# A change to a kernel

A Trainium2 kernel in raw Bass. Each change is traced through the code before it is run; then its result is given, and at the end why.

## The inputs

From the reference program:

~~~python
kernel_name = 'mk_seq_preln_d2_jaxref_r8_c53f82'
~~~

The reference program's inputs, by name, type and shape:

~~~text
L0_attn_x: float32 [2, 1024, 256]
L0_attn_Wq: float32 [256, 256]
L0_attn_Wk: float32 [256, 256]
L0_attn_Wv: float32 [256, 256]
L0_attn_Wo: float32 [256, 256]
L0_ffn_weight: float32 [256, 256]
L0_ffn_gamma: float32 [256]
L0_ffn_beta: float32 [256]
L0_ffn_ln_weight: float32 [256]
L0_ffn_ln_bias: float32 [256]
L1_attn_W_Q: float32 [16, 256, 128]
L1_attn_W_K: float32 [16, 256, 128]
L1_attn_W_V: float32 [16, 256, 128]
L1_attn_W_O: float32 [16, 128, 256]
L1_attn_b_Q: float32 [16, 128]
L1_attn_b_K: float32 [16, 128]
L1_attn_b_V: float32 [16, 128]
L1_attn_b_O: float32 [256]
L1_ffn_gate_weight: float32 [64, 256]
L1_ffn_Wg: float32 [64, 176, 256]
L1_ffn_Wu: float32 [64, 176, 256]
L1_ffn_Wd: float32 [64, 256, 176]
L1_ffn_Sg: float32 [352, 256]
L1_ffn_Su: float32 [352, 256]
L1_ffn_Sd: float32 [256, 352]
~~~

## The kernel

This version passes the check below. Parts that the changes do not touch are left out, as marked.

~~~python
from contextlib import ExitStack
import numpy as np
import concourse.bass as bass
from concourse import mybir
F32 = mybir.dt.float32
F16 = mybir.dt.float16
BF16 = mybir.dt.bfloat16
U32 = mybir.dt.uint32
ALU = mybir.AluOpType
ACT = mybir.ActivationFunctionType
AX = mybir.AxisListType
ds = bass.ds
P = 128
B, S, D = 2, 1024, 256
T = B * S
NT = T // P
BT = S // P
DC = D // P
H = 16
DH0 = D // H
DH1 = 128
EPS = 1e-5
THETA = 10000.0
E, M, C = 64, 176, 96
MH = M // 2
# ... lines 26 to 32 stand in the diff
STOP = None
def constants():
    inv = THETA ** (-np.arange(0, DH0, 2, dtype=np.float32) / DH0)
# ... lines 36 to 39 left out
    rope = np.stack([cos, sin], 1).reshape(BT, P, 2, DH0).transpose(1, 0, 2, 3)
    ident = np.eye(P, dtype=np.float32)
    mask = np.where(np.arange(P)[:, None] >= np.arange(P)[None, :], 0.0, NEG).astype(np.float32)
    before = (np.arange(P)[:, None] < np.arange(P)[None, :]).astype(np.float32)
# ... lines 44 to 51 left out
def build(nc, t_in, out):
    g = Prog()
    with ExitStack() as ctx:
        def sb(name, shape, dt=F32, c=ctx):
            return c.enter_context(nc.sbuf_tensor(name, shape, dt))
        made = {}
        def sem(name):
            if name not in made:
                made[name] = ctx.enter_context(nc.semaphore(name))
            return made[name]
        g.sb, g.sem, g.t = sb, sem, t_in
        g.bank = [ctx.enter_context(nc.psum_tensor(f"bank{i}", [P, 2, 512], F32)) for i in range(4)]
        g.x = sb("x", [P, NT, D])
        g.xT = sb("xT", [P, DC, T])
# ... lines 66 to 68 left out
        g.maskb = sb("maskb", [P, P], BF16)
        g.rstd = sb("rstd", [P, NT])
        g.zero = sb("zero", [P, K * T * D // P // ZD])
# ... lines 72 to 83 stand in the diff
            return finish(nc, g, out)
        with ExitStack() as c1:
            ffn_weights(nc, g, c1)
            norm(nc, g, "n1", "ffn")
# ... lines 88 to 96 stand in the diff
        if STOP == "att1":
            return finish(nc, g, out)
        moe(nc, g, out)
def finish(nc, g, out):
    s_out = g.sem("dbg_out")
    with nc.Block() as block:
        @block.sync
        def _(sp):
            sp.dma_start(out.rearrange("b (n p) d -> p (b n) d", p=P), g.x[:, :, :]).then_inc(s_out, 16)
            sp.wait_ge(s_out, 16)
def load(nc, g):
    s_x, s_c, s_v = g.sem("ld_x"), g.sem("ld_const"), g.sem("ld_cast")
    with ExitStack() as c:
        maskf = g.sb("maskf", [P, P], F32, c)
        with nc.Block() as block:
            @block.sync
            def _(sp):
# ... lines 114 to 126 stand in the diff
                dve.tensor_copy(g.identh[:, :], g.identf[:, :]).then_inc(s_v, 1)
                dve.tensor_copy(g.identb[:, :], g.identf[:, :]).then_inc(s_v, 1)
# ... lines 129 to 138 stand in the diff
        sq = g.sb(f"{tag}_sq", [P, NT], F32, c)
        tmp = g.sb(f"{tag}_tmp", [P, 2, NT], F32, c)
        xn = g.xn if kind == "keep" else g.sb(f"{tag}_xnb", [P, NT, D], F32, c)
        ve = tmp[:, 0, :]
        t1 = tmp[:, 1, :]
        levels = 2 if kind == "ffn" else 1
        with nc.Block() as block:
            def evac(eng, p):
                eng.wait_ge(s_tr, p + 1)
# ... lines 148 to 161 left out
                ins.then_inc(s_ev[p % 2], 1)
            @block.vector
            def _(dve):
# ... lines 165 to 170 left out
                for t in range(NT):
                    dve.bn_stats(st[:, t, :], g.x[:, t, :]).then_inc(s_st, 1)
                for t in range(NT):
                    dve.wait_ge(s_st, t + 1)
# ... lines 175 to 178 left out
                for lv in range(levels):
# ... lines 180 to 187 left out
                    if lv == 0:
                        chained(dve.tensor_tensor(r, one, t1, ALU.mult))
                    else:
                        chained(dve.tensor_tensor(one, one, t1, ALU.mult))
                        chained(dve.tensor_tensor(r, r, one, ALU.mult))
                    if lv + 1 < levels:
                        chained(dve.tensor_tensor(t1, r, r, ALU.mult))
                        chained(dve.tensor_tensor(t1, t1, mv[:, :, 1], ALU.mult))
# ... lines 196 to 210 stand in the diff
                    pe.wait_ge(s_xn, 2 * p + 2)
                    if p >= 2:
                        pe.wait_ge(s_ev[p % 2], p // 2)
                    for c_ in range(DC):
                        for j in range(2):
# ... lines 216 to 243 stand in the diff
                        pe.wait_ge(s_rot, t - 1)
                        pe.wait_ge(s_v, t - 1)
                    for half in range(2):
                        cols = slice(0, 512) if half == 0 else slice(512, 768)
                        for c_ in range(DC):
                            ins = pe.matmul(g.bank[2 * half + t % 2][:, 0, 0:cols.stop - cols.start],
                                            g.xT[:, c_, t * P:(t + 1) * P], w[:, c_, cols],
                                            start=(c_ == 0), stop=(c_ == DC - 1))
# ... lines 252 to 258 stand in the diff
                    dve.wait_ge(s_add, t + 1)
                    dve.wait_ge(s_hi, t + 1)
                    r = rot[t % 2][:, 0, :].rearrange("p (q h d) -> p q h d", q=2, h=H)
                    hs = slice(t // BT * H, (t // BT + 1) * H)
                    for q in range(2):
                        part = g.qk[:, hs, t % BT, q, :]
                        ins = dve.tensor_tensor(part[:, :, DH0:2 * DH0], r[:, q], part[:, :, 0:DH0], ALU.subtract)
                    ins.then_inc(s_lo, 1)
                for t in range(NT):
                    dve.wait_ge(s_mm, t + 1)
# ... lines 269 to 286 left out
            def _(pool):
                pool.memset(g.qk[:, B * H:B * H + 2, :, :, :], 0.0)
                for t in range(NT):
                    pool.wait_ge(s_rot, t + 1)
                    r = rot[t % 2]
                    pool.tensor_tensor(r[:, 0, :], r[:, 0, :], r[:, 1, :], ALU.add).then_inc(s_add, 1)
            @block.scalar
            def _(act):
                for t in range(NT):
                    act.wait_ge(s_mm, t + 1)
                    hs = slice(t // BT * H, (t // BT + 1) * H)
                    act.activation(g.v0[:, hs, t % BT, :], g.bank[2 + t % 2][:, 0, 0:D].rearrange(
                        "p (h d) -> p h d", d=DH0), ACT.Copy).then_inc(s_v, 1)
                    act.wait_ge(s_add, t + 1)
                    r = rot[t % 2][:, 0, :].rearrange("p (q h d) -> p q h d", q=2, h=H)
                    for q in range(2):
                        ins = act.activation(g.qk[:, hs, t % BT, q, 0:DH0], r[:, q], ACT.Copy)
                    ins.then_inc(s_hi, 1)
def l0_attention(nc, g):
# ... lines 306 to 309 left out
    VW = 32
# ... lines 311 to 313 left out
    st_ready, e_ready, s1_ready, m_ready, misc_ready, misc_dve, misc_act, pv_ready, zt_out, s_inv, s_pre = \
        [g.sem(f"a0_{n}") for n in names]
    w_in = [g.sem(f"a0_w{i}") for i in range(2)]
    v_in = g.sem("a0_v_in")
    P0, ZT, MA, MB = 0, 4, 5, 6
    with ExitStack() as c:
# ... lines 320 to 339 left out
        with nc.Block() as block:
            @block.gpsimd
            def _(pool):
                for i in range(2):
                    pool.memset(qh[i][:, :, :, 4 * DH0:R], 0.0).then_inc(s_pre, 1)
                pool.wait_ge(s_pre, 2)
                for i in range(2):
                    pool.memset(qh[i][:, :, 1, 4 * DH0:4 * DH0 + 1], 1.0).then_inc(s_pre, 1)
                for i in range(4):
                    pool.memset(vh[i][:, :, DH0 + 1:VW], 0.0).then_inc(s_pre, 1)
                    pool.memset(vh[i][:, :, DH0:DH0 + 1], 1.0).then_inc(s_pre, 1)
# ... lines 351 to 379 left out
            def max_scores(pe, t, s):
                i = BT - 1 - t
                ps = s1_place(t)
                for c4 in range(-(-(i + 1) // 4)):
                    w_ = min(4, i + 1 - 4 * c4) * P
# ... lines 385 to 399 left out
            def _(pe):
# ... lines 401 to 421 left out
                def body(n, s):
# ... lines 423 to 434 left out
                    for k in range(BT):
# ... lines 436 to 439 left out
                        for c4 in range(-(-width // 512)):
                            w_ = min(512, width - c4 * 512)
# ... lines 442 to 493 left out
            def rows_out(act, half, s):
                cols = slice(512, 1024) if half == 0 else slice(0, 512)
                return act.activation(qT[s][64:65, cols], misc[64:65, :], ACT.Copy)
            @block.scalar
            def _(act):
# ... lines 499 to 503 left out
                for half in range(2):
                    act.wait_ge(misc_ready, 9 + half)
                    rows_out(act, half, 0).then_inc(misc_act, 1)
# ... lines 507 to 520 left out
            def _(dve):
# ... lines 522 to 525 left out
                def z_out(n, count):
                    dve.wait_ge(misc_ready, count)
                    zv = misc[:, 0:2 * P].rearrange("p (a q v) -> p a q v", a=2, v=VW)
                    dve.reciprocal(rinv[:, :, :], zv[:, :, :, DH0]).then_inc(s_inv, 1)
                    dve.wait_ge(s_inv, n + 1)
                    dst = g.zl[:, ds(n, 1), :].rearrange("p o (q a d) -> p (o a) q d", q=CH, a=2)
                    dve.tensor_tensor(dst, zv[:, :, :, 0:DH0],
                                      rinv[:, :, :].unsqueeze(3).to_broadcast([P, 2, CH, DH0]),
                                      ALU.mult).then_inc(misc_dve, 1)
# ... lines 535 to 540 left out
                def body(n, s):
# ... lines 542 to 547 left out
                        if k == 4:
                            z_out(n, n * 7 + (PRO_MISC + ZT + 1))
                    dve.wait_ge(pv_ready, n * BT + 2 * BT)
# ... lines 551 to 556 stand in the diff
    GU = BT + NCH
    blocks = [BT - j for j in range(BT)]
    chunks = [-(-n // 4) for n in blocks]
    first = [sum(chunks[:j]) for j in range(BT + 1)]
    TC = first[BT]
    s_ready, m_ready, e_ready, r_ready, t_ready, g_ready, hi_ready, w_split = \
        [g.sem(f"a1_{n}") for n in ("scores", "max", "exp", "inv", "turned", "g_ready", "hi_ready", "w_split")]
    g_free = [g.sem("a1_g_even_free"), g.sem("a1_g_odd_free")]
    t_dve, t_act = g.sem("a1_t_dve"), g.sem("a1_t_act")
    w_in = [g.sem(f"a1_w{i}") for i in range(2)]
# ... lines 567 to 569 left out
        items, use = [], 6 if is_first else 4
# ... lines 571 to 594 left out
    with ExitStack() as c:
# ... lines 596 to 633 left out
        def prep_lo(dve, k, par, ps, n, use):
# ... lines 635 to 637 left out
            elif k < 4:
                cols = slice((k % 2) * 512, (k % 2 + 1) * 512)
# ... lines 640 to 644 left out
        with nc.Block() as block:
            @block.sync
            def _(sp):
                def fetch(h, par):
                    if not isinstance(h, int) or N0 + h >= 2:
                        sp.wait_ge(w_split, h * WS + (N0 - 1) * WS)
                    sp.dma_start(g.wh[par][:, :, :], g.t["wqkv1"][ds(h, 1), :, :, :].rearrange(
                        "o p c n -> (o p) c n")).then_inc(w_in[par], 16)
                fetch(0, 0)
                fetch(1, 1)
                with sp.Fori(1, H // 2) as pair:
                    fetch(pair * 2, 0)
                    fetch(pair * 2 + 1, 1)
            @block.gpsimd
            def _(pool):
                zeros = g.zero[:, 0:DC * 3 * P].rearrange("p (c n) -> p c n", c=DC)
                def split(h, par):
                    if not isinstance(h, int) or N0 + h >= 2:
                        pool.wait_ge(s_ready, h * BT + ((N0 - 2) * BT + 1))
                    pool.wait_ge(w_in[par], h * 8 + (N0 * 8 + 16 - 8 * par))
                    w = g.wh[par]
                    pool.tensor_tensor(w[:, :, :], w[:, :, :], g.wscale[:, :, :], ALU.mult).then_inc(w_split, 1)
# ... lines 667 to 673 stand in the diff
                split(0, 0)
                split(1, 1)
                with pool.Fori(1, H // 2) as pair:
                    split(pair * 2, 0)
                    split(pair * 2 + 1, 1)
            @block.tensor
            def _(pe):
                pe.wait_ge(w_split, N0 * WS + WS)
# ... lines 682 to 687 left out
                def head(eng, n, par, items):
                    start = items is first_items and b == 0
                    for kind, j, before, u in items:
                        p_ = 1 - par if before else par
                        if kind == "scores":
# ... lines 693 to 698 left out
                            for c4 in range(-(-nb // 4)):
                                w_ = min(4, nb - 4 * c4) * P
# ... lines 701 to 732 left out
                        else:
                            if j == 0:
                                eng.wait_ge(w_split, n * WS + 2 * WS)
# ... lines 736 to 738 left out
            def turned_copy(eng, is_act, n, j, before, items):
                nn = n - 1 if before else n
                for k in range(chunks[j]):
# ... lines 742 to 747 left out
                    w_ = min(4, blocks[j] - 4 * k) * P
# ... lines 749 to 753 left out
            def _(act):
# ... lines 755 to 757 left out
                def head(eng, n, par, items):
                    for kind, j, before, u in items:
                        if kind == "scores":
# ... lines 761 to 763 left out
                            w_ = blocks[j] * P
# ... lines 765 to 782 left out
            def _(dve):
# ... lines 784 to 786 left out
                def head(eng, n, par, items):
                    for kind, j, before, u in items:
                        if kind == "scores":
                            eng.wait_ge(s_ready, n * BT + (j + 1))
                            w_ = blocks[j] * P
# ... lines 792 to 805 left out
def proj_out(nc, g, tag, layer, b=0):
# ... lines 807 to 810 left out
    s_t, s_c, s_mm, s_add, s_w = [g.sem(f"{tag}_{n}") for n in ("turn", "copy", "mm", "add", "w")]
# ... lines 812 to 814 left out
    with ExitStack() as c:
# ... lines 816 to 818 left out
        with nc.Block() as block:
# ... lines 820 to 845 left out
            def _(dve):
                def add(n):
# ... lines 848 to 851 left out
                    dve.tensor_tensor(g.x[:, t, :], g.bank[2 + n % 2][:, 0, 0:D], g.x[:, t, :],
                                      ALU.add).then_inc(s_add, 1)
                for n, t in enumerate(tiles):
                    for r in range(GR):
# ... lines 856 to 858 left out
                        if n >= 2:
                            dve.wait_ge(s_mm, N0 + n - 1)
                        dst = zT[n % 2][:, 4 * r:4 * r + nk, :]
                        src = g.bank[m % 2][:, 0, 0:nk * P].rearrange("p (k q) -> p k q", k=nk)
                        if layer:
                            bv = g.bv[:, 4 * r:4 * r + nk].unsqueeze(2).to_broadcast([P, nk, P])
                            dve.tensor_tensor(dst, src, bv, ALU.add).then_inc(s_c, 1)
# ... lines 866 to 870 left out
            if not layer:
                @block.scalar
                def _(act):
                    for t in tiles:
                        b0 = t // BT
                        src = g.zl[:, 1 + b0 * H:1 + (b0 + 1) * H, (t % BT) * DH0:(t % BT + 1) * DH0]
                        act.activation(g.z[:, t, :].rearrange("p (h d) -> p h d", d=DH0), src,
                                       ACT.Copy).then_inc(s_z, 1)
            if layer:
                @block.gpsimd
                def _(pool):
                    for n, t in enumerate(tiles):
                        pool.tensor_tensor(g.x[:, b * BT + t, :], g.x[:, b * BT + t, :], g.bo[:, :],
                                           ALU.add).then_inc(s_bo, 1)
def ffn_weights(nc, g, c1):
# ... lines 886 to 889 left out
    s_in, s_ch, s_ab, s_all = [g.sem(f"fw_{n}") for n in ("in", "chain", "absmax", "all")]
    s_sg = g.sem("fw_sign")
    with ExitStack() as c:
# ... lines 893 to 895 left out
        with nc.Block() as block:
            @block.sync
            def _(sp):
                sp.dma_start(w[:, :, :], g.t["ffn_w"].rearrange("(c p) n -> p c n", p=P)).then_inc(s_in, 16)
                sp.dma_start(gam[:, :], g.t["gamma"].partition_broadcast(P)).then_inc(s_in, 16)
                sp.dma_start(g.beta[:, :], g.t["beta"].partition_broadcast(P)).then_inc(s_in, 16)
                sp.dma_start(g.lnw[:, :], g.t["ln_w"]).then_inc(s_in, 16)
                sp.dma_start(g.lnb[:, :], g.t["ln_b"]).then_inc(s_in, 16)
            @block.vector
            def _(dve):
                dve.wait_ge(s_in, 80)
                dve.tensor_reduce(am[:, 0:1], w[:, :, :], AX.XY, ALU.max,
                                  apply_absolute_value=True).then_inc(s_ab, 1)
                dve.wait_ge(s_all, 1)
                dve.tensor_scalar(gam[:, :], gam[:, :], am[:, 1:2], None, ALU.mult).then_inc(s_ch, 1)
                dve.wait_ge(s_ch, 1)
                dve.wait_ge(s_sg, 1)
                dve.tensor_tensor(g.wf[:, :, :], g.wf[:, :, :],
                                  gam[:, :].unsqueeze(1).to_broadcast([P, DC, D]), ALU.mult).then_inc(s_ch, 1)
                dve.wait_ge(s_ch, 2)
            @block.gpsimd
            def _(pool):
                pool.wait_ge(s_ab, 1)
                pool.partition_all_reduce(am[:, 1:2], am[:, 0:1], P, bass.bass_isa.ReduceOp.max).then_inc(s_all, 1)
            @block.scalar
            def _(act):
                act.wait_ge(s_in, 80)
                act.activation(g.wf[:, :, :], w[:, :, :], ACT.Sign).then_inc(s_sg, 1)
def l0_ffn(nc, g):
    s_mm, s_bt, s_add = [g.sem(f"f0_{n}") for n in ("mm", "beta", "add")]
    with nc.Block() as block:
        @block.tensor
        def _(pe):
            for t in range(NT):
                if t >= 4:
                    pe.wait_ge(s_add, t - 3)
                for c_ in range(DC):
                    ins = pe.matmul(g.bank[t % 4][:, 0, 0:D], g.xT[:, c_, t * P:(t + 1) * P], g.wf[:, c_, :],
                                    start=(c_ == 0), stop=(c_ == DC - 1))
                ins.then_inc(s_mm, 1)
        @block.gpsimd
        def _(pool):
            for t in range(NT):
                pool.tensor_tensor(g.x[:, t, :], g.x[:, t, :], g.beta[:, :], ALU.add).then_inc(s_bt, 1)
        @block.vector
        def _(dve):
            for t in range(NT):
                dve.wait_ge(s_mm, t + 1)
                dve.wait_ge(s_bt, t + 1)
                dve.tensor_tensor(g.x[:, t, :], g.bank[t % 4][:, 0, 0:D], g.x[:, t, :], ALU.add).then_inc(s_add, 1)
def l1_buffers(nc, g, c2):
    g.wh = [g.sb(f"wh{i}", [P, DC, 3 * P], F32, c2) for i in range(2)]
    g.wsplit = [[g.sb(f"wsplit{i}{a}", [P, DC, 3 * P], F16, c2) for a in range(2)] for i in range(2)]
    g.xs = [g.sb(f"x_part{a}", [P, DC, T], F16, c2) for a in range(2)]
    g.vh = [g.sb(f"vh{i}", [P, BT, P], F32, c2) for i in range(2)]
    g.z = g.sb("z1", [P, BT, H * DH1], F32, c2)
    g.wo1 = g.sb("wo1", [P, H, D], F32, c2)
    g.bqk = g.sb("bqk1", [P, H, 2], F32, c2)
# ... lines 954 to 986 stand in the diff
    with ExitStack() as c:
        g.wk = g.sb("wk", [P, NT, 8], F32, c)
        g.src = g.sb("src", [C, E], U32, c)
        g.dst = g.sb("dst", [C, E], U32, c)
        g.wovT = g.sb("wovT", [E, T], F32, c)
# ... lines 992 to 998 stand in the diff
            with ExitStack() as c3:
                router(nc, g, c3)
# ... lines 1001 to 1017 stand in the diff
    iota = g.sb("iota", [P, C], F32, c)
    token = g.sb("token", [P, NT], F32, c)
# ... lines 1020 to 1032 left out
    g8 = g.sb("g8", [P, NT, 8], F32, c)
    gi = g.sb("gi", [P, NT, 8], U32, c)
    gif = g.sb("gif", [P, NT, 8], F32, c)
# ... lines 1036 to 1043 stand in the diff
                                                       ("gu", "silu", "h", "down", "add", "idx", "scatter", "const")]
    s_oh, s_eh, s_ph, s_used, s_sel, s_wov, s_wt, s_we = [g.sem(f"r_{n}") for n in
                                                         ("onehot", "at_expert", "at_slot", "used", "selected",
                                                          "wov", "wov_turned", "wov_evac")]
    g.s_wgu = [g.sem(f"x_wgu{i}") for i in range(XB)]
# ... lines 1049 to 1052 left out
    NQ = T // 512
    with nc.Block() as block:
        @block.sync
        def _(sp):
            for dst, name in ((gate, "gate"), ):
                sp.dma_start(dst[:, :, :], g.t[name].rearrange("(c p) n -> p c n", p=P)).then_inc(s_in, 16)
            sp.dma_start(before[:, :], g.t["c_before"]).then_inc(s_in, 16)
            sp.dma_start(iota[:, :], g.t["c_iota"]).then_inc(s_in, 16)
# ... lines 1061 to 1067 stand in the diff
        gu_steps = [(q, m) for q in range(NQ) for m in range(NMS)]
        @block.tensor
        def _(pe):
            pe.wait_ge(s_in, 80)
            for t in range(NT):
                for c_ in range(DC):
# ... lines 1074 to 1088 stand in the diff
            for n in range(len(gu_steps)):
                gate_up(n)
            pe.wait_ge(s_m, 1)
            for half in range(2):
                pe.matmul(g.bank[1][:, half, :], beforeb[:, :],
                          mask[:, half * 8:half * 8 + 8, :].rearrange("p t e -> p (t e)"), start=True, stop=False)
                pe.matmul(g.bank[1][:, half, :], onesb[:, :],
                          cm[:, half * 8:half * 8 + 8, :].rearrange("p t e -> p (t e)"), start=False, stop=True)
            pe.matmul(count, onesb[:, :], cm[:, NT, :], start=True, stop=True).then_inc(s_pos, 1)
            def shared_down(t):
                if t == 0:
                    pe.wait_ge(s_h, len(gu_steps))
# ... lines 1101 to 1107 stand in the diff
            shared_down(1)
            pe.wait_ge(s_wov, 1)
            for q in range(NQ):
# ... lines 1111 to 1127 left out
        def _(act):
            act.wait_ge(s_ex, 1)
            act.activation(sc[:, :, :], tmp[:, :, :], ACT.Exp).then_inc(s_ex, 1)
            for n in range(len(gu_steps)):
# ... lines 1132 to 1138 stand in the diff
                               ACT.Copy).then_inc(s_we, 1)
        @block.vector
        def _(dve):
# ... lines 1142 to 1147 left out
            done = 0
            def shared(upto):
                nonlocal done
# ... lines 1151 to 1158 stand in the diff
            chained(dve.memset(onesb[:, :], 1.0))
            chained(dve.memset(cm[:, 0, :], 0.0))
            dve.wait_ge(s_lg, 1)
            mx, rs = small[:, 0, :], small[:, 1, :]
            chained(dve.tensor_reduce(mx, logits, AX.X, ALU.max))
            dve.tensor_tensor(tmp[:, :, :], logits, mx.unsqueeze(2).to_broadcast([P, NT, E]),
                              ALU.subtract).then_inc(s_ex, 1)
# ... lines 1166 to 1235 left out
            for t in range(NT):
                dve.wait_ge(s_dn, t + 1)
                dve.tensor_tensor(g.x[:, t, :], g.bank[2 + t % 2][:, 0, 0:D], g.x[:, t, :], ALU.add).then_inc(s_add, 1)
        @block.gpsimd
        def _(pool):
            pool.wait_ge(s_in, 80)
            for k in range(K):
                pool.wait_ge(s_oh, k + 1)
                if k >= 2:
                    pool.wait_ge(s_used, k - 1)
                pool.tensor_tensor(eh[k % 2][:, :, 0, :], oh[:, k], token[:, :].unsqueeze(2).to_broadcast(
                    [P, NT, E]), ALU.mult).then_inc(s_eh, 1)
                pool.tensor_scalar(eh[k % 2][:, :, 1, :], oh[:, k], float(k + 1), None, ALU.mult).then_inc(s_eh, 1)
            pool.wait_ge(g.s_zero, 16 * ZD)
def experts(nc, g, c):
    rows = [g.sb(f"x_rows{i}", [C, XG, D], F32, c) for i in range(XB // XG)]
    xeT = [g.sb(f"x_T{i}", [P, 2, DC, C], F32, c) for i in range(2)]
    sg = [g.sb(f"x_sg{i}", [MH, 2, C], F32, c) for i in range(2)]
# ... lines 1254 to 1256 left out
    s_row = [g.sem(f"x_row{i}") for i in range(NR)]
    s_out = [g.sem(f"x_out{i}") for i in range(NR)]
    s_t, s_tc, s_gu, s_sil, s_h, s_dn, s_o = [g.sem(f"x_{n}") for n in ("t", "tc", "gu", "silu", "h", "down", "o")]
# ... lines 1260 to 1262 left out
    with nc.Block() as block:
        @block.sync
        def _(sp):
            with sp.Fori(1, E // XB) as i:
                for s in range(XB):
                    sp.wait_ge(s_dn, i * XB + (s - XB + 3))
                    sp.dma_start(g.wgu[s][:, :, :], g.t["wgu"][ds(i * XB + s, 1), :, :, :].rearrange(
                        "o p c n -> (o p) c n")).then_inc(g.s_wgu[s], 16)
                    sp.dma_start(g.wd[s][:, :, :], g.t["wd"][ds(i * XB + s, 1), :, :, :].rearrange(
                        "o p c n -> (o p) c n")).then_inc(g.s_wgu[s], 16)
        @block.gpsimd
        def _(pool):
# ... lines 1275 to 1280 left out
            for e in range(E):
# ... lines 1282 to 1285 left out
                if e >= XG and e % XG == 2:
                    done = e // XG - 1
# ... lines 1288 to 1352 left out
        def _(act):
# ... lines 1354 to 1357 left out
            def silu(e, s):
                act.wait_ge(s_gu, e + 5)
                act.wait_ge(s_h, e + 1)
                act.activation(sg[s % 2][:, :, :], g.bank[1][0:MH, s % 2, 0:2 * C].rearrange(
                    "p (m c) -> p m c", c=C), ACT.Silu).then_inc(s_sil, 1)
            def out_rows(i, e, s):
# ... lines 1364 to 1367 left out
                act.activation(orow[s // XG][:, s % XG, :], g.bank[2][0:C, s % 2, 0:D], ACT.Copy).then_inc(s_o, 1)
# ... lines 1369 to 1376 left out
        def _(dve):
            dve.nop().then_inc(s_tc, 2)
            dve.nop().then_inc(s_h, 2)
            def turned(p_num, s):
                dve.wait_ge(s_t, p_num + 1)
                dve.wait_ge(s_gu, p_num * 2 + 2)
                dve.tensor_copy(xeT[(s // 2) % 2].rearrange("p a c n -> p (a c n)"),
                                g.bank[0][:, (s // 2) % 2, 0:2 * DC * C]).then_inc(s_tc, 1)
            def product(e, s):
                dve.wait_ge(s_sil, e + 1)
                dve.wait_ge(s_dn, e + 1)
                dve.tensor_tensor(h[s % 2][:, :, :], g.bank[1][0:MH, s % 2, 2 * C:4 * C].rearrange(
                    "p (m c) -> p m c", c=C), sg[s % 2][:, :, :], ALU.mult).then_inc(s_h, 1)
            walk(dve, turned, product, lambda i, e, s: None)
def combine(nc, g, c, out):
# ... lines 1392 to 1394 left out
    s_g = [g.sem(f"c_load{i}") for i in range(NB)]
    s_acc, s_st, s_l, s_mm = g.sem("c_acc"), g.sem("c_store"), g.sem("c_last"), g.sem("c_mm")
# ... lines 1397 to 1399 left out
    with nc.Block() as block:
        @block.scalar
        def _(act):
            act.dma_start(last[:, :], g.lrows).then_inc(s_l, 16)
            for t in range(NT):
                if t >= NB:
                    act.wait_ge(s_acc, STEPS * (t - NB + 1))
                act.dma_start(rows[t % NB][:, :, :], kv[:, t, :, :]).then_inc(s_g[t % NB], 16)
        @block.tensor
        def _(pe):
            pe.wait_ge(s_l, 16)
            for t in range(NT):
                if t >= 4:
                    pe.wait_ge(s_acc, STEPS * (t - 3))
                pe.matmul(g.bank[t % 4][:, 0, 0:D], g.wovT[:, t * P:(t + 1) * P], last[:, :], start=True,
                          stop=True).then_inc(s_mm, 1)
        @block.vector
        def _(dve):
            for t in range(NT):
                dve.wait_ge(s_g[t % NB], 16 * (t // NB + 1))
                for k in range(K):
                    if k:
                        dve.wait_ge(s_acc, STEPS * t + k)
                    dve.scalar_tensor_tensor(g.x[:, t, :], rows[t % NB][:, k, :], g.wk[:, t, k:k + 1],
                                             g.x[:, t, :], ALU.mult, ALU.add).then_inc(s_acc, 1)
                dve.wait_ge(s_mm, t + 1)
                dve.wait_ge(s_acc, STEPS * t + K)
                dve.tensor_tensor(g.x[:, t, :], g.bank[t % 4][:, 0, 0:D], g.x[:, t, :], ALU.add).then_inc(s_acc, 1)
        @block.sync
        def _(sp):
            for t in range(NT):
                sp.wait_ge(s_acc, STEPS * (t + 1))
                sp.dma_start(ov[:, t, :], g.x[:, t, :]).then_inc(s_st, 16)
            sp.wait_ge(s_st, 16 * NT)
def kernel(**inputs):
# ... lines 1435 to 1439 left out
    host = {
# ... lines 1441 to 1450 left out
        "wo1": a["L1_attn_W_O"].transpose(1, 0, 2),
        "b_QK": np.stack([a["L1_attn_b_Q"].T, a["L1_attn_b_K"].T], 2), "b_V": a["L1_attn_b_V"].T,
        "b_O": a["L1_attn_b_O"],
        "gate": a["L1_ffn_gate_weight"].T,
        "wgu": _np.concatenate([a["L1_ffn_Wg"], a["L1_ffn_Wu"]], axis=1).transpose(0, 2, 1).reshape(
            E, DC, P, 2 * M).transpose(0, 2, 1, 3),
# ... lines 1457 to 1463 stand in the diff
    arrays, t_in = {}, {}
    for name, arr in host.items():
        arrays[f"in_{name}"] = _np.ascontiguousarray(arr)
        t_in[name] = nc.dram_tensor(f"in_{name}", arr.shape, _mybir.dt.from_np(arr.dtype), kind="ExternalInput").ap()
    out = nc.dram_tensor("out_0", (B, S, D), _mybir.dt.float32, kind="ExternalOutput").ap()
# ... lines 1469 to 1471 left out
~~~

## The check

Each version is built for the chip and then run in the instruction-level simulator with its race detector on. The run must end, and the outputs must be finite and agree with the reference within bounds. A version can fail by a data race, a semaphore race, a deadlock, NaN or inf, wrong values, a read of memory that it has not written, or a refusal by the build. The simulator fills memory that was never written with NaN and refuses most reads of bytes that still belong to an earlier tile.

## Change 1, to the kernel above

~~~diff
--- before.py
+++ after.py
@@ -26,7 +26,8 @@
 K, NG, TG = 6, 8, 3
 GS = E // NG
 MS = 352
-NMS = MS // MH
+SM = [(m, min(P, MS - m)) for m in range(0, MS, P)]
+NMS = len(SM)
 NEG = -1e30
 OOB = 65536
 ZD = 24
@@ -72,12 +73,13 @@
         g.xrows = nc.dram_tensor("token_rows", (T, D), F32, kind="Internal").ap()
         g.krows = nc.dram_tensor("choice_rows", (K * T, D), F32, kind="Internal").ap()
         g.lrows = nc.dram_tensor("last_rows", (E, D), F32, kind="Internal").ap()
-        g.s_zero, g.s_memset = sem("zeros_landed"), sem("zeros_ready")
+        g.s_zero = sem("zeros_landed")
         g.mean = sb("mean", [P, NT])
         load(nc, g)
-        norm(nc, g, "n0", None)
         with ExitStack() as c0:
-            l0_qkv(nc, g, c0)
+            with ExitStack() as cw:
+                norm(nc, g, "n0", None, l0_buffers(nc, g, c0, cw))
+                l0_qkv(nc, g)
             l0_attention(nc, g)
             proj_out(nc, g, "o0", 0)
         if STOP == "att0":
@@ -88,9 +90,9 @@
             l0_ffn(nc, g)
         if STOP == "ffn0":
             return finish(nc, g, out)
-        norm(nc, g, "n2", None)
         with ExitStack() as c2:
-            l1_buffers(nc, g, c2)
+            norm(nc, g, "n2", "split", l1_buffers(nc, g, c2))
+            l1_scales(nc, g)
             for b in range(B):
                 l1_attention(nc, g, b)
                 proj_out(nc, g, "o1", 1, b)
@@ -114,13 +116,9 @@
                 sp.dma_start(g.identf[:, :], g.t["c_ident"]).then_inc(s_c, 16)
                 sp.dma_start(maskf[:, :], g.t["c_mask"]).then_inc(s_c, 16)
                 sp.dma_start(g.x[:, :, :], g.t["x"].rearrange("b (n p) d -> p (b n) d", p=P)).then_inc(s_x, 16)
-                sp.wait_ge(g.s_memset, 1)
-                zv = g.krows.rearrange("(z p n) d -> z p (n d)", p=P, z=ZD)
-                for z in range(ZD):
-                    sp.dma_start(zv[z], g.zero[:, :]).then_inc(g.s_zero, 16)
             @block.gpsimd
             def _(pool):
-                pool.memset(g.zero[:, :], 0.0).then_inc(g.s_memset, 1)
+                pool.memset(g.zero[:, :], 0.0)
             @block.vector
             def _(dve):
                 dve.wait_ge(s_c, 32)
@@ -129,10 +127,11 @@
                 dve.tensor_copy(g.maskb[:, :], maskf[:, :]).then_inc(s_v, 1)
                 dve.wait_ge(s_x, 16)
                 dve.wait_ge(s_v, 3)
-def norm(nc, g, tag, kind):
+def norm(nc, g, tag, kind, loads=None):
     s_st, s_ag, s_sq, s_ch = [g.sem(f"{tag}_{n}") for n in ("stats", "aggr", "sqrt", "chain")]
     s_xn, s_tr = g.sem(f"{tag}_xn"), g.sem(f"{tag}_tr")
     s_ev = [g.sem(f"{tag}_evac{i}") for i in range(2)]
+    s_hi, s_st2 = g.sem(f"{tag}_hi"), g.sem(f"{tag}_stored")
     with ExitStack() as c:
         st = g.sb(f"{tag}_st", [P, NT, 6], F32, c)
         mv = g.sb(f"{tag}_mv", [P, NT, 2], F32, c)
@@ -196,15 +195,31 @@
                 for t in range(NT):
                     dve.tensor_scalar(xn[:, t, :], g.x[:, t, :], g.mean[:, t:t + 1], g.rstd[:, t:t + 1],
                                       ALU.subtract, ALU.mult).then_inc(s_xn, 1)
-                for p in range(1, NT // 2, 2):
-                    evac(dve, p)
+                if kind == "split":
+                    for p in range(NT // 2):
+                        for c_ in range(DC):
+                            cols = slice(p * 256, (p + 1) * 256)
+                            dve.wait_ge(s_hi, DC * p + c_ + 1)
+                            ins = dve.tensor_tensor(g.xs[1][:, c_, cols], g.bank[p % 2][:, 0, c_ * 256:(c_ + 1) * 256],
+                                                    g.xs[0][:, c_, cols], ALU.subtract)
+                        ins.then_inc(s_ev[p % 2], 1)
+                else:
+                    for p in range(1, NT // 2, 2):
+                        evac(dve, p)
             @block.scalar
             def _(act):
                 for lv in range(levels):
                     act.wait_ge(s_ch, 3 if lv == 0 else 11)
                     act.activation(sq[:, :], ve, ACT.Sqrt).then_inc(s_sq, 1)
-                for p in range(0, NT // 2, 2):
-                    evac(act, p)
+                if kind == "split":
+                    for p in range(NT // 2):
+                        act.wait_ge(s_tr, p + 1)
+                        for c_ in range(DC):
+                            act.activation(g.xs[0][:, c_, p * 256:(p + 1) * 256],
+                                           g.bank[p % 2][:, 0, c_ * 256:(c_ + 1) * 256], ACT.Copy).then_inc(s_hi, 1)
+                else:
+                    for p in range(0, NT // 2, 2):
+                        evac(act, p)
             @block.tensor
             def _(pe):
                 for p in range(NT // 2):
@@ -216,28 +231,39 @@
                             ins = pe.transpose(g.bank[p % 2][:, 0, (2 * c_ + j) * P:(2 * c_ + j + 1) * P],
                                                xn[:, 2 * p + j, c_ * P:(c_ + 1) * P], g.identf[:, :])
                     ins.then_inc(s_tr, 1)
-def l0_qkv(nc, g, c0):
+            @block.sync
+            def _(sp):
+                if loads:
+                    loads(sp)
+                if kind == "keep":
+                    xv = g.xrows.rearrange("(n p) d -> p n d", p=P)
+                    for q in range(4):
+                        sp.wait_ge(s_xn, 4 * q + 4)
+                        sp.dma_start(xv[:, 4 * q:4 * q + 4, :], xn[:, 4 * q:4 * q + 4, :]).then_inc(s_st2, 16)
+                    sp.wait_ge(s_st2, 64)
+def l0_buffers(nc, g, c0, c):
     g.qk = g.sb("qk_parts", [P, B * H + 2, BT, 2, 2 * DH0], F16, c0)
     g.v0 = g.sb("v0", [P, B * H, BT, DH0], F32, c0)
     g.zl = g.sb("z_by_head", [P, B * H + 1, BT * DH0], F32, c0)
     g.wo0 = g.sb("wo0", [P, DC, D], F32, c0)
-    s_w, s_mm = g.sem("q0_w"), g.sem("q0_mm")
-    s_wo, s_sw = g.sem("q0_wo"), g.sem("q0_scaled")
+    g.w0 = g.sb("wqkv0", [P, DC, 3 * D], F32, c)
+    g.rope = g.sb("rope", [P, BT, 2, DH0], F32, c)
+    s_in = g.sem("q0_in")
+    def loads(sp):
+        sp.dma_start(g.w0[:, :, :], g.t["wqkv0"].rearrange("(c p) n -> p c n", p=P)).then_inc(s_in, 16)
+        sp.dma_start(g.rope[:, :, :, :], g.t["c_rope"]).then_inc(s_in, 16)
+        sp.dma_start(g.wo0[:, :, :], g.t["wo0"].rearrange("(c p) n -> p c n", p=P)).then_inc(s_in, 16)
+        sp.wait_ge(s_in, 48)
+    return loads
+def l0_qkv(nc, g):
+    w, rope = g.w0, g.rope
+    s_mm, s_sw = g.sem("q0_mm"), g.sem("q0_scaled")
     s_rot, s_v, s_add, s_hi, s_lo = [g.sem(f"q0_{n}") for n in ("rot", "v", "add", "hi", "lo")]
     with ExitStack() as c:
-        w = g.sb("wqkv0", [P, DC, 3 * D], F32, c)
-        rope = g.sb("rope", [P, BT, 2, DH0], F32, c)
         rot = [g.sb(f"rot{i}", [P, 2, 2 * D], F32, c) for i in range(2)]
         with nc.Block() as block:
-            @block.sync
-            def _(sp):
-                sp.dma_start(w[:, :, :], g.t["wqkv0"].rearrange("(c p) n -> p c n", p=P)).then_inc(s_w, 16)
-                sp.dma_start(rope[:, :, :, :], g.t["c_rope"]).then_inc(s_w, 16)
-                sp.dma_start(g.wo0[:, :, :], g.t["wo0"].rearrange("(c p) n -> p c n", p=P)).then_inc(s_wo, 16)
-                sp.wait_ge(s_wo, 16)
             @block.tensor
             def _(pe):
-                pe.wait_ge(s_w, 32)
                 pe.wait_ge(s_sw, 1)
                 for t in range(NT):
                     if t >= 2:
@@ -252,7 +278,6 @@
                     ins.then_inc(s_mm, 1)
             @block.vector
             def _(dve):
-                dve.wait_ge(s_w, 32)
                 dve.tensor_scalar(w[:, :, D:2 * D], w[:, :, D:2 * D], float(DH0) ** -0.5, None,
                                   ALU.mult).then_inc(s_sw, 1)
                 def low(t):
@@ -551,6 +576,11 @@
                     dve.tensor_copy(zts[s % 2][:, :], zT).then_inc(zt_out, 1)
                 bodies(dve, body)
                 z_out(NH, PRO_MISC + 7 * NH + 1)
+            @block.sync
+            def _(sp):
+                zv = g.krows.rearrange("(z p n) d -> z p (n d)", p=P, z=ZD)
+                for z in range(ZD):
+                    sp.dma_start(zv[z], g.zero[:, :]).then_inc(g.s_zero, 16)
 def l1_attention(nc, g, b):
     AHEAD = {0: 0, 1: 1, 4: 2, 5: 3, 6: 4, 7: 5}
     NCH = len(AHEAD)
@@ -667,7 +697,7 @@
                     pool.wait_ge(w_split, h * WS + (N0 * WS + 1))
                     pool.tensor_tensor(g.wsplit[par][0][:, :, :], w[:, :, :], zeros, ALU.add).then_inc(w_split, 1)
                     pool.tensor_tensor(g.bias[par][:, :], g.bqk[:, ds(h, 1), :].rearrange("p o q -> p (o q)"),
-                                       g.zero[:, 0:2], ALU.add).then_inc(w_split, 1)
+                                       g.bscale[:, :], ALU.mult).then_inc(w_split, 1)
                     pool.wait_ge(w_split, h * WS + (N0 * WS + 3))
                     pool.tensor_tensor(g.wsplit[par][1][:, :, :], w[:, :, :], g.wsplit[par][0][:, :, :],
                                        ALU.subtract).then_inc(w_split, 1)
@@ -954,33 +984,24 @@
     g.bv = g.sb("bv1", [P, H], F32, c2)
     g.bias = [g.sb(f"bias{i}", [P, 2], F32, c2) for i in range(2)]
     g.wscale = g.sb("wscale", [P, DC, 3 * P], F32, c2)
+    g.bscale = g.sb("bscale", [P, 2], F32, c2)
     g.bo = g.sb("bo1", [P, D], F32, c2)
-    s_in, s_b = g.sem("l1_in"), g.sem("l1_bias")
+    s_in = g.sem("l1_in")
+    def loads(sp):
+        sp.dma_start(g.bqk[:, :, :], g.t["b_QK"]).then_inc(s_in, 16)
+        sp.dma_start(g.bv[:, :], g.t["b_V"]).then_inc(s_in, 16)
+        sp.dma_start(g.bo[:, :], g.t["b_O"].partition_broadcast(P)).then_inc(s_in, 16)
+        sp.dma_start(g.wo1[:, :, :], g.t["wo1"]).then_inc(s_in, 16)
+        sp.wait_ge(s_in, 64)
+    return loads
+def l1_scales(nc, g):
     with nc.Block() as block:
-        @block.sync
-        def _(sp):
-            sp.dma_start(g.bqk[:, :, :], g.t["b_QK"]).then_inc(s_in, 16)
-            sp.dma_start(g.bv[:, :], g.t["b_V"]).then_inc(s_in, 16)
-            sp.dma_start(g.bo[:, :], g.t["b_O"].partition_broadcast(P)).then_inc(s_in, 16)
-            sp.dma_start(g.wo1[:, :, :], g.t["wo1"]).then_inc(s_in, 16)
-            sp.wait_ge(s_in, 64)
         @block.gpsimd
         def _(pool):
             pool.memset(g.wscale[:, :, 0:P], float(DH1) ** -0.5)
             pool.memset(g.wscale[:, :, P:3 * P], 1.0)
-        @block.scalar
-        def _(act):
-            for q in range(4):
-                cols = slice(q * 512, (q + 1) * 512)
-                act.activation(g.xs[0][:, :, cols], g.xT[:, :, cols], ACT.Copy).then_inc(s_b, 1)
-        @block.vector
-        def _(dve):
-            for q in range(4):
-                cols = slice(q * 512, (q + 1) * 512)
-                dve.wait_ge(s_b, q + 1)
-                dve.tensor_tensor(g.xs[1][:, :, cols], g.xT[:, :, cols], g.xs[0][:, :, cols], ALU.subtract)
-            dve.wait_ge(s_in, 64)
-            dve.tensor_scalar(g.bqk[:, :, 0], g.bqk[:, :, 0], float(DH1) ** -0.5, None, ALU.mult)
+            pool.memset(g.bscale[:, 0:1], float(DH1) ** -0.5)
+            pool.memset(g.bscale[:, 1:2], 1.0)
 XB = 8
 XG = 4
 def moe(nc, g, out):
@@ -992,7 +1013,6 @@
         with ExitStack() as c1:
             g.xn = g.sb("xn", [P, NT, D], F32, c1)
             norm(nc, g, "n3", "keep")
-            store_rows(nc, g)
         with ExitStack() as c2:
             g.wgu = [g.sb(f"wgu{i}", [P, DC, 2 * M], F32, c2) for i in range(XB)]
             g.wd = [g.sb(f"wd{i}", [MH, 2, D], F32, c2) for i in range(XB)]
@@ -1001,17 +1021,10 @@
             experts(nc, g, c2)
         with ExitStack() as c4:
             combine(nc, g, c4, out)
-def store_rows(nc, g):
-    s_st = g.sem("rows_stored")
-    with nc.Block() as block:
-        @block.sync
-        def _(sp):
-            sp.dma_start(g.xrows.rearrange("(n p) d -> p n d", p=P), g.xn[:, :, :]).then_inc(s_st, 16)
-            sp.wait_ge(s_st, 16)
 def router(nc, g, c):
     gate = g.sb("gate", [P, DC, E], F32, c)
     sgu = g.sb("sgu", [P, DC, 2 * MS], F32, c)
-    sd = g.sb("sd", [MH, NMS, D], F32, c)
+    sd = g.sb("sd", [P, NMS, D], F32, c)
     before = g.sb("before", [P, P], F32, c)
     beforeb = g.sb("beforeb", [P, P], BF16, c)
     onesb = g.sb("onesb", [P, P], BF16, c)
@@ -1036,8 +1049,8 @@
     gmask = g.sb("gmask", [P, 2, NT, NG], F32, c)
     cnt = g.sb("cnt", [P, E], F32, c)
     v = g.sb("v", [P, K, NT], F32, c)
-    hT = g.sb("shared_h", [MH, NMS, T], F32, c)
-    sg = [g.sb(f"shared_g{i}", [MH, 512], F32, c) for i in range(2)]
+    hT = g.sb("shared_h", [P, NMS, T], F32, c)
+    sg = [g.sb(f"shared_g{i}", [P, 512], F32, c) for i in range(2)]
     s_in, s_ch, s_lg, s_ex, s_m, s_pos, s_w = [g.sem(f"r_{n}") for n in
                                               ("in", "chain", "logits", "exp", "mask", "pos", "weights")]
     s_gu, s_sil, s_h, s_dn, s_add, s_idx, s_sc, s_cst = [g.sem(f"r_{n}") for n in
@@ -1061,7 +1074,8 @@
             sp.dma_start(token[:, :], g.t["c_token"]).then_inc(s_in, 16)
             sp.dma_start(last[:, :], g.t["c_last"]).then_inc(s_in, 16)
             sp.dma_start(sgu[:, :, :], g.t["sgu"]).then_inc(s_w, 16)
-            sp.dma_start(sd[:, :, :], g.t["sd"]).then_inc(s_w, 16)
+            for i, (m, w_) in enumerate(SM):
+                sp.dma_start(sd[0:w_, i, :], g.t["sd"][m:m + w_, :]).then_inc(s_w, 16)
             for e in range(XB):
                 sp.dma_start(g.wgu[e][:, :, :], g.t["wgu"][e]).then_inc(g.s_wgu[e], 16)
                 sp.dma_start(g.wd[e][:, :, :], g.t["wd"][e]).then_inc(g.s_wgu[e], 16)
@@ -1074,15 +1088,16 @@
                     ins = pe.matmul(logits[:, t, :], g.xT[:, c_, t * P:(t + 1) * P], gate[:, c_, :],
                                     start=(c_ == 0), stop=(c_ == DC - 1))
             ins.then_inc(s_lg, 1)
-            pe.wait_ge(s_w, 32)
+            pe.wait_ge(s_w, 16 + 16 * NMS)
             def gate_up(n):
                 q, m = gu_steps[n]
+                m0, w_ = SM[m]
                 if n >= 2:
                     pe.wait_ge(s_h, n - 1)
                 for half in range(2):
                     for c_ in range(DC):
-                        ins = pe.matmul(g.bank[2 + half][0:MH, n % 2, :],
-                                        sgu[:, c_, half * MS + m * MH:half * MS + (m + 1) * MH],
+                        ins = pe.matmul(g.bank[2 + half][0:w_, n % 2, :],
+                                        sgu[:, c_, half * MS + m0:half * MS + m0 + w_],
                                         g.xT[:, c_, q * 512:(q + 1) * 512],
                                         start=(c_ == 0), stop=(c_ == DC - 1))
                 ins.then_inc(s_gu, 1)
@@ -1101,7 +1116,8 @@
                 if t >= 2:
                     pe.wait_ge(s_add, t - 1)
                 for m in range(NMS):
-                    ins = pe.matmul(g.bank[2 + t % 2][:, 0, 0:D], hT[:, m, t * P:(t + 1) * P], sd[:, m, :],
+                    w_ = SM[m][1]
+                    ins = pe.matmul(g.bank[2 + t % 2][:, 0, 0:D], hT[0:w_, m, t * P:(t + 1) * P], sd[0:w_, m, :],
                                     start=(m == 0), stop=(m == NMS - 1))
                 ins.then_inc(s_dn, 1)
             shared_down(0)
@@ -1132,7 +1148,8 @@
                 act.wait_ge(s_gu, n + 1)
                 if n >= 2:
                     act.wait_ge(s_h, n - 1)
-                act.activation(sg[n % 2][:, :], g.bank[2][0:MH, n % 2, :], ACT.Silu).then_inc(s_sil, 1)
+                w_ = SM[gu_steps[n][1]][1]
+                act.activation(sg[n % 2][0:w_, :], g.bank[2][0:w_, n % 2, :], ACT.Silu).then_inc(s_sil, 1)
             for q in range(NQ):
                 act.wait_ge(s_wt, q + 1)
                 act.activation(g.wovT[:, q * 512:(q + 1) * 512], g.bank[2 + q % 2][0:E, 1, :],
@@ -1151,8 +1168,9 @@
                 while done < upto:
                     q, m = gu_steps[done]
                     dve.wait_ge(s_sil, done + 1)
-                    dve.tensor_tensor(hT[:, m, q * 512:(q + 1) * 512], g.bank[3][0:MH, done % 2, :],
-                                      sg[done % 2][:, :], ALU.mult).then_inc(s_h, 1)
+                    w_ = SM[m][1]
+                    dve.tensor_tensor(hT[0:w_, m, q * 512:(q + 1) * 512], g.bank[3][0:w_, done % 2, :],
+                                      sg[done % 2][0:w_, :], ALU.mult).then_inc(s_h, 1)
                     done += 1
             dve.wait_ge(s_in, 80)
             chained(dve.tensor_copy(beforeb[:, :], before[:, :]))
@@ -1457,7 +1475,7 @@
         "wd": a["L1_ffn_Wd"].transpose(0, 2, 1).reshape(E, 2, MH, D).transpose(0, 2, 1, 3),
         "sgu": _np.concatenate([a["L1_ffn_Sg"].T, a["L1_ffn_Su"].T], axis=1).reshape(
             DC, P, 2 * MS).transpose(1, 0, 2),
-        "sd": a["L1_ffn_Sd"].T.reshape(NMS, MH, D).transpose(1, 0, 2),
+        "sd": a["L1_ffn_Sd"].T,
     }
     host.update(constants())
     nc = _bacc.Bacc("TRN2", target_bir_lowering=False, num_devices=1)
~~~

### Trace

1. The diff, in order.
- Constants: `SM = [(0,128),(128,128),(256,96)]`, `NMS` 4→3.
- build: `s_memset` is gone; `l0_buffers`/`l1_buffers` run before norms n0/n2 and return `loads`; `l1_scales` is new.
- load: the 24 zeroing DMAs leave, and the memset of `g.zero` loses its increment.
- norm: new semaphores `hi` and `stored`, a "split" evacuation from `bank[0..1][:,0]` into `g.xs`, and a sync stream.
- l0_qkv: weight loads are moved out, and the `s_w`/`s_wo` waits are removed.
- l0_attention: a sync stream writes `krows` and increments `s_zero`.
- l1_attention: the bias becomes `bqk * bscale`.
- l1_buffers: old conversions and the `bqk` scaling are removed; `bscale` is added.
- moe: `store_rows` is replaced by four stores in norm n3.
- router: `sd`, `hT`, `sg` get 128 partitions; slices use `w_`; the `s_w` count changes; host `sd` is 2-D.

2. Shared expert slices. For m=0 the gate columns are 0:128 and the up columns 352:480. For m=2 they are 256:352 and 608:704, and 704 is the declared width `2 * MS`. Stationary widths are 128,128,96; output is `[0:w_, n % 2, :]`, 512 fp32, exactly one bank. `sd` rows 0:128, 128:256 and 256:352 fill `sd[0:w_, i, :]` for i=0,1,2. The host array is `Sd.T`, 352 by 256, so rows match. `s_w` receives 16+3·16=64, and PE waits `16 + 16 * NMS`=64. Closed.

3. Are the unused 32 rows of the last chunk ever read? DVE writes `hT[0:96, 2, ...]`, ACT writes `sg[n % 2][0:96]`, and the down matmul reads `hT[0:w_, m, ...]` and `sd[0:w_, m, :]` with w_=96. Rows 96:128 are neither written nor read. The contraction is 128+128+96=352.

4. Router counts. `gu_steps` has 4·3=12 entries. At n=2 PE waits `s_h` ≥ 1, at n=6 ≥ 5, at n=11 ≥ 10, so the previous use of slot n%2 is finished. ACT waits the same value before reusing `sg[n % 2]`. `shared_down(0)` waits 12, which DVE reaches after `done`=12. The calls of `shared(upto)` are left out, so their arguments cannot be checked. PSUM banks for gate and up remain `bank[2]` and `bank[3]`, so the Silu read and the product read are in different banks.

5. Norm "split", p=0. PE transposes four blocks into `bank[0][:,0,0:512]` and increments `s_tr`. ACT waits 1, copies columns 0:256 to `xs[0][:,0,0:256]` (`s_hi`=1), then 256:512 to `xs[0][:,1,0:256]` (`s_hi`=2). DVE waits 1 and 2 and subtracts. For p=3 DVE waits 7 and 8; for p=7, 15 and 16, the final total. Is the high half written before DVE reads it? `dve.wait_ge(s_hi, DC * p + c_ + 1)` counts exactly those ACT completions.

6. PSUM reuse. `s_ev[p % 2]` now rises once per p, on the second subtraction. PE at p=2 waits `s_ev[0]`≥1, at p=7 `s_ev[1]`≥3, supplied by p=1,3,5. The second subtraction follows both ACT reads through `s_hi`, and DVE is strict FIFO. PE cannot overwrite a pending read. Column placement: block `(2*c_+j)*P` lies in `c_*256:(c_+1)*256`, with tokens 2p+j landing in `p*256:(p+1)*256`. Correct.

7. Can ACT and DVE be in the same bank together? After `s_hi`=1, DVE may read `bank[0][:,0,0:256]` while ACT reads columns 256:512 of that same 2 KiB bank. No wait separates them. The Trainium skill's PSUM page says that even two reads by different engines in one bank × quadrant collide on silicon and can return wrong data. This is a real chip hazard. Both accesses are reads, however; byte ordering against the PE write is complete by step 6. Whether the simulator's detector treats read against read as a conflict is not settled by the printed code. It stays open as the main risk.

8. Is stale `xT` consumed after n2? The split norm does not write it. The printed layer-1 preparation makes `wsplit` for all 3P columns and `xs` for both parts; n3 rewrites `xT` before the router. The projection lines are left out, so the exclusive use of `xs` is only consistent, not shown.

9. Layer-1 loads. n2's sync stream issues four loads and waits 64 on `l1_in` before its block ends, so `bqk`, `bv`, `bo` and `wo1` exist. `l1_scales` writes wscale whole (0:P, P:3P) and bscale columns 0 and 1. Pool later computes bias = bqk·[128^-0.5, 1], replacing the removed in-place scaling once. Both inputs and output are `[P,2]` in SBUF, and each Q7 core reads its own partitions. Head and batch repeats do not rescale `bqk`. Closed by `g.bscale[:, :], ALU.mult`.

10. Layer-0 loads. Three DMAs total 48 and `sp.wait_ge(s_in, 48)` holds inside norm n0's block. l0_qkv then scales K columns on DVE; PE still waits `s_sw`. Removing the `s_w` waits leaves no unloaded read across the block boundary. `g.w0` and `g.rope` live in `cw`, which closes after l0_qkv; `qk`, `v0`, `zl`, `wo0` live in `c0` until proj_out. The exits are nested properly.

11. Space. Persistent buffers printed are about 38 KiB. Layer-1 buffers are 123096 bytes (about 120 KiB), dominated by z at 65536; norm adds 16384+704. The sum is about 175 KiB plus lines 66-68, well under 208 KiB. Layer 0 is smaller. Router `hT` falls from 32768 to 24576 bytes.

12. `g.zero`. Its Pool memset has no increment now; readers are in later blocks. Its width is 6·2048·256/128/24=1024. The 24 stores give `s_zero`=384, and Pool waits `16 * ZD`=384 in the router, before experts. The source persists in ctx and is never rewritten, so stores that outlive l0_attention are harmless. Whether lines 351-379 already register a sync stream in that block is left out.

13. Row stores in n3. q=0 waits `s_xn`≥4, q=3 waits 16; each store reads only those four tiles. Only the total 64 is waited, so separate DMA completions cannot fool a partial wait. `xn` stays alive until that wait. PE only reads it. The ffn norm has no loads and issues nothing on sync.

14. Weighing. All printed counts, extents and lifetimes close. The riskiest new access is the DVE subtraction from the bank ACT is still reading: its data dependence closes at the `s_hi` wait, but bank exclusivity does not. A bank check covering two reads would make this the first failure; an ordinary memory race check would not. The forecast is a pass, with a bank conflict the leading alternative.

Verdict before the run: it passes the check (chance of passing: 70 in 100).

### Result

The version failed with a data race.

~~~text
PsumBankConflict: PSUM bank conflict (core 0): DVE READ(bank0) and the earlier Activation READ(bank0) both use PSUM bank 0, partitions 0-31, and nothing orders them: the earlier instruction is Activation instruction #477 and engine DVE is only synchronized with Activation instructions through #476.
Prior Instruction I-2991 : ACT Activation out=[dt.float16@x_part0_set+2048:[[4096, 128], [1, 256]]] in=[dt.float32@bank0_set+256:[[1024, 128], [1, 256]], 0, 1, 0] func=ActivationFunctionType.Copy  update:S[n2_hi]++1
Current Instruction I-2954 : DVE TensorTensor wait:S[n2_hi]>=1 out=[dt.float16@x_part1_set:[[4096, 128], [1, 256]]] in=[dt.float32@bank0_set:[[1024, 128], [1, 256]], dt.float16@x_part0_set:[[4096, 128], [1, 256]]] op=AluOpType.subtract 
~~~

## Trying a fix

Step 7 found this: in n2, instruction I-2954 waits for n2_hi>=1 and reads columns 0:256 of bank 0, unordered with I-2991's read at +256. The added wait `DC * p + c_ + 1` must cover both ACT copies of p before either subtraction.

~~~diff
--- before.py
+++ after.py
@@ -200,5 +200,5 @@
                         for c_ in range(DC):
                             cols = slice(p * 256, (p + 1) * 256)
-                            dve.wait_ge(s_hi, DC * p + c_ + 1)
+                            dve.wait_ge(s_hi, DC * p + DC)
                             ins = dve.tensor_tensor(g.xs[1][:, c_, cols], g.bank[p % 2][:, 0, c_ * 256:(c_ + 1) * 256],
                                                     g.xs[0][:, c_, cols], ALU.subtract)
~~~

DVE now waits for 2 at p=0 and 16 at p=7, the last total, so no cycle arises. ACT's next copies use the other bank; its return to this one goes through `s_ev`, PE and `s_tr`. No space or count changes. The remaining risk is a later fault that this one hid, such as the sync stream in l0_attention or the router's left-out `shared` calls. A pass is likelier. Chance of passing: 82 in 100.

The patched version passed the check.

The run confirms that waiting for both ACT copies of a page clears the conflict and uncovers no later fault; the patched version was not run on a chip. The patch cures the fault. It gives up only the overlap of DVE's first subtraction with ACT's second copy of the same bank, which was the fault itself. ACT may still work one page ahead, in the other bank. Of the two risks named before the run, the sync stream of `l0_attention` stands in a block that comes before norm n2 in `build`, so it is not a later fault that this one could hide; only the wait for its stores, in the router, comes after.

## Why change 1 failed

Two engines need an ordering per PSUM bank × quadrant even when both only read and their columns are disjoint; the rule comes from the message and the Trainium skill's PSUM page. Before the change, `evac` gave even pages to ACT and odd pages to DVE, and the fp16 split read `g.xT` in SBUF.

The hazard is real on a chip as well: for two such reads that overlap in time, that page reports `PSUM_COLLISION`, status 1004 and mostly wrong data. This kernel on a chip: not run.

The trace in hindsight. Step 7 found the exact pair and cited the rule that read against read collides, then left it open: "Whether the simulator's detector treats read against read as a conflict is not settled". Step 14 turned that into a pass by setting a bank check against an "ordinary memory race check". The rule by bank × quadrant pointed the other way, and the run of the failing version settled that the check applies it.

Step 14's "All printed counts, extents and lifetimes close" was thus no ground for a pass: the awaited counts of step 5 cover the data that each subtraction uses, but not the bank. The trace also did not compare the new split with the passing kernel, where ACT and DVE took different pages.

The run of the patched version bears out the deciding counts of steps 2, 4, 6 and 12. In step 11 the layer-1 and norm figures hold, but the printed persistent buffers come to 37248 bytes, about 36 KiB and not 38, so the sum is about 173 KiB; the conclusion that it fits is unchanged.

To carry over. When two engines access one PSUM bank and quadrant, check that each access of the one is ordered before or after each access of the other, not only the accesses to the columns consumed. Two reads need this order too.
